# Start-up and first-image reordering of a GroupNorm plus attention kernel: weight folding, the first normalisation split by column half, PE warm-up matmuls, and a separate first softmax schedule

A Trainium2 kernel in raw Bass, reviewed for correctness before it was run.

## The reference

~~~python
import numpy as np
import jax
import jax.numpy as jnp
def _softmax(x, axis=-1):
    return jax.nn.softmax(x, axis=axis)
def _gelu(x):
    return jax.nn.gelu(x, approximate=True)
def _silu(x):
    return jax.nn.silu(x)
def _sigmoid(x):
    return jax.nn.sigmoid(x)
def _layernorm(x, axis=-1, eps=1e-5):
    m = jnp.mean(x, axis=axis, keepdims=True)
    v = jnp.var(x, axis=axis, keepdims=True)
    return (x - m) / jnp.sqrt(v + eps)
def _scatter_add(tgt, idx, src, axis=0):
    return tgt.at[idx].add(src)
def _segment_sum(src, seg, n):
    return jax.ops.segment_sum(src, seg, n)
kernel_name = 'mk_conv_preact_d1_conv_nhwc256_868303'
def setup_inputs(seed: int = 0):
    np.random.seed(seed)
    _w = jnp.asarray
    def _rec_inputs():
        import jax
        import jax.numpy as jnp
        _gk = jax.random.key(seed)
        x = 7.22e-05 + 1 * jax.random.normal(jax.random.fold_in(_gk, 1), (32, 32, 32, 256), jnp.float32)
        return x
    x = _rec_inputs()
    def _L0_conv_setup():
        import jax, jax.numpy as jnp
        import numpy as np
        C = 256
        key = jax.random.key(seed)
        ks = jax.random.split(key, 9)
        B, H, W = (32, 32, 32)
        s = C ** (-0.5)
        inputs = jax.random.normal(ks[0], (B, H, W, C), jnp.float32)
        Wq = jax.random.normal(ks[1], (C, C), jnp.float32) * s
        Wk = jax.random.normal(ks[2], (C, C), jnp.float32) * s
        Wv = jax.random.normal(ks[3], (C, C), jnp.float32) * s
        Wo = jax.random.normal(ks[4], (C, C), jnp.float32) * s
        bq = jnp.zeros((C,), jnp.float32)
        bk = jnp.zeros((C,), jnp.float32)
        bv = jnp.zeros((C,), jnp.float32)
        bo = jnp.zeros((C,), jnp.float32)
        return {'inputs': inputs, 'Wq': Wq, 'bq': bq, 'Wk': Wk, 'bk': bk, 'Wv': Wv, 'bv': bv, 'Wo': Wo, 'bo': bo}
    _L0_conv_all = _L0_conv_setup()
    _L0_conv_in = {k: v for k, v in _L0_conv_all.items() if k in ('Wq', 'bq', 'Wk', 'bk', 'Wv', 'bv', 'Wo', 'bo', )}
    del _L0_conv_all
    return {
        "x": x,
        "L0_conv_Wq": _L0_conv_in["Wq"],
        "L0_conv_bq": _L0_conv_in["bq"],
        "L0_conv_Wk": _L0_conv_in["Wk"],
        "L0_conv_bk": _L0_conv_in["bk"],
        "L0_conv_Wv": _L0_conv_in["Wv"],
        "L0_conv_bv": _L0_conv_in["bv"],
        "L0_conv_Wo": _L0_conv_in["Wo"],
        "L0_conv_bo": _L0_conv_in["bo"],
    }
def reference(x, L0_conv_Wq, L0_conv_bq, L0_conv_Wk, L0_conv_bk, L0_conv_Wv, L0_conv_bv, L0_conv_Wo, L0_conv_bo):
    import jax
    import jax.numpy as jnp
    def _L0_conv_ref(inputs, Wq, bq, Wk, bk, Wv, bv, Wo, bo):
        import jax, jax.numpy as jnp
        import numpy as np
        C = 256
        B, H, W, c = inputs.shape
        scale = jnp.float32(c) ** (-0.5)
        x = inputs.reshape(B, H * W, c)
        q = x @ Wq + bq
        k = x @ Wk + bk
        v = x @ Wv + bv
        scores = jnp.einsum('bnc,bmc->bnm', q, k) * scale
        attn = jax.nn.softmax(scores, axis=-1)
        attended = jnp.einsum('bnm,bmc->bnc', attn, v)
        out = attended @ Wo + bo
        return out.reshape(B, H, W, c)
    def _gn(v, G=32, eps=1e-5):
        B_, H_, W_, C_ = v.shape
        g = v.reshape(B_, H_, W_, G, C_ // G)
        m = jnp.mean(g, axis=(1, 2, 4), keepdims=True)
        s = jnp.var(g, axis=(1, 2, 4), keepdims=True)
        return ((g - m) / jnp.sqrt(s + eps)).reshape(v.shape)
    def _ln_c(v, eps=1e-6):
        m = jnp.mean(v, axis=-1, keepdims=True)
        s = jnp.var(v, axis=-1, keepdims=True)
        return (v - m) / jnp.sqrt(s + eps)
    def _ln_t(v, eps=1e-5):
        m = jnp.mean(v, axis=-1, keepdims=True)
        s = jnp.var(v, axis=-1, keepdims=True)
        return (v - m) / jnp.sqrt(s + eps)
    def _to_tokens(v):
        B_, H_, W_, C_ = v.shape
        return v.reshape(B_, H_ * W_, C_)
    def _from_tokens(t, like):
        return t.reshape(like.shape)
    x = x + _L0_conv_ref(_gn(x), L0_conv_Wq, L0_conv_bq, L0_conv_Wk, L0_conv_bk, L0_conv_Wv, L0_conv_bv, L0_conv_Wo, L0_conv_bo)
    return x
_drawn_inputs = setup_inputs
def setup_inputs(seed=0):
    import zlib
    import numpy as np
    out = dict(_drawn_inputs(seed))
    spreads = {'L0_conv_bq': (0.0, 0.8),
     'L0_conv_bk': (0.0, 0.8),
     'L0_conv_bv': (0.0, 0.1),
     'L0_conv_bo': (0.0, 0.1)}
    factors = {}
    for name, (base, spread) in spreads.items():
        noise = np.random.default_rng([zlib.crc32(name.encode()), seed]).standard_normal(out[name].shape)
        drawn = base * np.exp(spread * noise) if base else spread * noise
        out[name] = jnp.asarray(drawn.astype(out[name].dtype))
    for name, factor in factors.items():
        out[name] = (out[name] * factor).astype(out[name].dtype)
    return out
~~~

## The kernel before

This version passed the check below.

~~~python
from contextlib import ExitStack
import concourse.bass as bass
from concourse import mybir
F32 = mybir.dt.float32
F32R = mybir.dt.float32r
ALU = mybir.AluOpType
ACT = mybir.ActivationFunctionType
AX_X = mybir.AxisListType.X
P = 128
GROUPS = 32
EPS = 1e-5
def attention_kernel(nc, x, x_turned, wq, bq, wk, bk, wv, bv, wo, bo, out):
    B, H, W, C = x.shape
    N = H * W
    T = N // P
    K = C // P
    CH = 2
    Q = N // CH
    TQ = Q // P
    GC = C // GROUPS
    PIECE = 2
    NP = T // PIECE
    SQ = 32
    NQ = P // SQ
    NG = SQ // GC
    QB = Q // SQ
    SB = 4
    VC = C + 2
    SCALE = float(C) ** -0.5
    x_v = x.rearrange("b h w c -> b (h w) c").rearrange("b (p t) c -> b p t c", t=T)
    out_v = out.rearrange("b h w c -> b (h w) c").rearrange("b (p t) c -> b p t c", t=T)
    with ExitStack() as ctx:
        def sb(name, shape, dt=F32):
            return ctx.enter_context(nc.sbuf_tensor(name, shape, dt))
        def sem(name):
            return ctx.enter_context(nc.semaphore(name))
        def banks(name, n):
            return [ctx.enter_context(nc.psum_tensor(f"{name}{i}", [P, 512], F32)) for i in range(n)]
        ps_s = banks("ps_s", SB)
        ps_o = banks("ps_o", TQ)
        ps_g = [ps_o[0], ps_o[1], ps_s[2], ps_s[3]]
        ps_turn = [ps_o[0], ps_o[1], ps_s[2]]
        ps_a, ps_vo, ps_gb, ps_ob = ps_s[0], ps_s[1], ps_s[3], ps_o[3]
        ident = sb("ident", [P, P])
        ones = sb("ones", [P, P])
        minus_half = sb("minus_half", [P, NG])
        a_hi = sb("a_hi", [P, K, C], F32R)
        a_lo = sb("a_lo", [P, K, C], F32R)
        vo_hi = sb("vo_hi", [P, K, C], F32R)
        vo_lo = sb("vo_lo", [P, K, C], F32R)
        g_bias = sb("g_bias", [P, K])
        out_bias = sb("out_bias", [P, C])
        x_t = sb("x_t", [P, K, N])
        h_hi = sb("h_hi", [P, K, N], F32R)
        h_lo = sb("h_lo", [P, K, N], F32R)
        g_hi = sb("g_hi", [P, K, N], F32R)
        g_lo = sb("g_lo", [P, K, N], F32R)
        v_hi = sb("v_hi", [P, T, VC], F32R)
        v_lo = sb("v_lo", [P, T, C], F32R)
        bn_parts = sb("bn_parts", [P, K, 2, 6])
        chan = sb("chan", [P, 2, SQ])
        chan_turned = sb("chan_turned", [P, 2, SQ])
        mean_sum = sb("mean_sum", [P, NG])
        dev = sb("dev", [P, NG, GC])
        dev2 = sb("dev2", [P, NG, GC])
        spread = sb("spread", [P, NG, GC])
        var_sum = sb("var_sum", [P, NG])
        g_var = sb("g_var", [P, NG])
        group_stats = sb("group_stats", [P, 2, NG])
        norm = sb("norm", [P, 2, SQ])
        s_buf = [sb(f"s_buf{c}", [P, T, Q]) for c in range(CH)]
        p_hi = [sb(f"p_hi{c}", [P, T, Q], F32R) for c in range(CH)]
        p_lo = [sb(f"p_lo{c}", [P, T, Q], F32R) for c in range(CH)]
        top2 = sb("top2", [P, 2, Q])
        top_turned = sb("top_turned", [P, Q])
        part_max = sb("part_max", [P, QB])
        parts = sb("parts", [SQ, NQ, QB])
        query_max = sb("query_max", [P, QB])
        row_max = sb("row_max", [P, Q])
        rden = sb("rden", [P, T])
        o_buf = [sb(f"o_buf{c}", [P, TQ, C]) for c in range(CH)]
        raw = s_buf[1][:, 0:4, :].rearrange("p w (k n) -> p w k n", k=K)
        turned = s_buf[1][:, 4:7, :].rearrange("p w (k n) -> p w k n", k=K)
        tail = s_buf[1][:, 7, :]
        bq_col, bv_col = tail[:, 0:K], tail[:, K:2 * K]
        bo_row = tail[0:1, 8:8 + C]
        bv_wide = o_buf[1][:, 0, 0:K * P].rearrange("p (k n) -> p k n", k=K)
        wqk_in = sem("wqk_in")
        wvo_in = sem("wvo_in")
        const_step = sem("const_step")
        w_turned_ps = sem("w_turned_ps")
        w_turned = sem("w_turned")
        bv_ready = sem("bv_ready")
        fold_ps = sem("fold_ps")
        fold_hi = sem("fold_hi")
        fold_done = sem("fold_done")
        x_copied = [sem(f"x_copied{c}") for c in range(CH)]
        xt_landed = [sem(f"xt_landed{k}") for k in range(K)]
        bn_done = sem("bn_done")
        chan_done = sem("chan_done")
        chan_turned_done = sem("chan_turned_done")
        mean_step = sem("mean_step")
        spread_step = sem("spread_step")
        var_done = sem("var_done")
        rstd_done = sem("rstd_done")
        norm_done = sem("norm_done")
        h_done = sem("h_done")
        h_hi_done = sem("h_hi_done")
        h_lo_done = sem("h_lo_done")
        g_ps = sem("g_ps")
        g_hi_done = sem("g_hi_done")
        g_lo_done = sem("g_lo_done")
        v_ps = sem("v_ps")
        v_hi_done = sem("v_hi_done")
        v_lo_done = sem("v_lo_done")
        s_ps = sem("s_ps")
        s_out = sem("s_out")
        top_step = sem("top_step")
        top_turned_done = sem("top_turned_done")
        part_max_done = sem("part_max_done")
        parts_gathered = sem("parts_gathered")
        query_max_done = sem("query_max_done")
        row_max_done = sem("row_max_done")
        diff_done = sem("diff_done")
        p_hi_done = sem("p_hi_done")
        p_done = sem("p_done")
        p_lo_done = sem("p_lo_done")
        o_ps = sem("o_ps")
        rden_done = sem("rden_done")
        o_out = sem("o_out")
        stored = [sem(f"stored{c}") for c in range(CH)]
        block = ctx.enter_context(nc.Block())
        def after(eng, semaphore, value):
            if not isinstance(value, int) or value > 0:
                eng.wait_ge(semaphore, value)
        def nothing(*_):
            pass
        def images(eng, body):
            body(0, True, False)
            with eng.Fori(1, B - 1) as b:
                body(b, False, False)
            body(B - 1, False, True)
        @block.sync
        def _(sp):
            def load_turned(b):
                after(sp, h_lo_done, b * 2)
                for k in range(K):
                    sp.dma_start(x_t[:, k, :], x_turned[b, k * P:(k + 1) * P, :]).then_inc(xt_landed[k], 16)
            def residual(b, c):
                after(sp, x_copied[c], b * 16)
                sp.dma_start(out_v[b, :, c * TQ:(c + 1) * TQ, :],
                             x_v[b, :, c * TQ:(c + 1) * TQ, :]).then_inc(x_copied[c], 16)
            def load_weight(n, w, landed):
                sp.dma_start(raw[:, n, :, :], w.rearrange("(k p) n -> p k n", p=P)).then_inc(landed, 16)
            load_weight(0, wq, wqk_in)
            load_weight(1, wk, wqk_in)
            with nc.allow_non_contiguous_dma(reason="a short vector, once"):
                sp.dma_start(bq_col, bq.rearrange("(k p) -> p k", p=P)).then_inc(wqk_in, 16)
            load_turned(0)
            load_weight(2, wv, wvo_in)
            load_weight(3, wo, wvo_in)
            with nc.allow_non_contiguous_dma(reason="a short vector, once"):
                sp.dma_start(bv_col, bv.rearrange("(k p) -> p k", p=P)).then_inc(wvo_in, 16)
            sp.dma_start(bo_row, bo.rearrange("(a n) -> a n", a=1)).then_inc(wvo_in, 16)
            residual(0, 0)
            residual(0, 1)
            def body(b, first, last):
                if not last:
                    load_turned(b + 1)
                    residual(b + 1, 0)
                    residual(b + 1, 1)
            images(sp, body)
            after(sp, x_copied[0], 16 * B)
            after(sp, x_copied[1], 16 * B)
            after(sp, stored[0], 16 * B)
            after(sp, stored[1], 16 * B)
        @block.gpsimd
        def _(pool):
            pool.memset(ident[:], 0.0).then_inc(const_step, 1)
            pool.memset(chan[:], 0.0).then_inc(const_step, 1)
            pool.memset(ones[:], 1.0).then_inc(const_step, 1)
            pool.memset(minus_half[:], -0.5).then_inc(const_step, 1)
            pool.memset(v_hi[:, :, C:C + 1].bitcast(F32), 1.0).then_inc(const_step, 1)
            pool.memset(v_hi[:, :, C + 1:VC].bitcast(F32), 0.0).then_inc(const_step, 1)
            pool.wait_ge(const_step, 6)
            pool.affine_select(out=ident[:], in_=ident[:], compare_op=ALU.not_equal, fill=1.0, base=0,
                               pattern=[[-1, P]], channel_multiplier=1).then_inc(const_step, 1)
            def store(b, c):
                after(pool, x_copied[c], b * 16 + 16)
                after(pool, o_out, b * 8 + (4 * c + 4))
                pool.dma_start(out_v[b, :, c * TQ:(c + 1) * TQ, :], o_buf[c][:],
                               accum_op=ALU.add).then_inc(stored[c], 16)
            def inverse_std(b):
                pool.wait_ge(var_done, b + 1)
                pool.tensor_tensor(group_stats[:, 1, :], g_var[:], minus_half[:], ALU.pow).then_inc(rstd_done, 1)
            inverse_std(0)
            def body(b, first, last):
                if not first:
                    store(b - 1, 1)
                if not last:
                    inverse_std(b + 1)
                store(b, 0)
            images(pool, body)
            store(B - 1, 1)
        @block.scalar
        def _(act):
            def h_parts(b):
                after(act, s_ps, b * 16)
                for k in range(K):
                    act.wait_ge(h_done, b * 2 + (k + 1))
                    nc.scalar.activation(h_hi[:, k, :], x_t[:, k, :], ACT.Copy).then_inc(h_hi_done, 1)
            def g_part(b, i):
                act.wait_ge(g_ps, b * 4 + (i + 1))
                c, k = i // 2, i % 2
                nc.scalar.activation(g_hi[:, k, c * Q:(c + 1) * Q], ps_g[i][:], ACT.Identity,
                                     bias=g_bias[:, k:k + 1]).then_inc(g_hi_done, 1)
            def v_part(b, i):
                act.wait_ge(v_ps, b * 4 + (i + 1))
                nc.scalar.activation(v_hi[:, 2 * i:2 * i + 2, 0:C], ps_g[i][:].rearrange("p (t n) -> p t n", t=2),
                                     ACT.Copy).then_inc(v_hi_done, 1)
            def scores_out(b, c, m):
                after(act, p_lo_done, b * 8 + (4 * c + m // PIECE + 1 - 8))
                act.wait_ge(s_ps, b * 16 + (8 * c + m + 1))
                nc.scalar.activation(s_buf[c][:, m, :], ps_s[(8 * c + m) % SB][:], ACT.Copy).then_inc(s_out, 1)
            def exponentials_hi(b, c, i):
                rows = slice(i * PIECE, (i + 1) * PIECE)
                if i == 0:
                    after(act, o_ps, b * 8 + (4 * c + 4 - 8))
                act.wait_ge(diff_done, b * 8 + (4 * c + i + 1))
                nc.scalar.activation(p_hi[c][:, rows, :], s_buf[c][:, rows, :], ACT.Exp,
                                     scale=SCALE).then_inc(p_hi_done, 1)
            def exponentials(b, c, i):
                piece = s_buf[c][:, i * PIECE:(i + 1) * PIECE, :]
                nc.scalar.activation(piece, piece, ACT.Exp, scale=SCALE).then_inc(p_done, 1)
            act.wait_ge(fold_ps, 1)
            nc.scalar.activation(a_hi[:], ps_a[:].rearrange("p (k n) -> p k n", k=K), ACT.Copy).then_inc(fold_hi, 1)
            h_parts(0)
            act.wait_ge(fold_ps, 3)
            nc.scalar.activation(vo_hi[:], ps_vo[:].rearrange("p (k n) -> p k n", k=K), ACT.Copy).then_inc(fold_hi, 1)
            act.wait_ge(fold_done, 2)
            for i in range(4):
                g_part(0, i)
            def softmax_beside(b, c, project):
                for i in range(NP - 1):
                    exponentials_hi(b, c, i)
                    if i == 1:
                        project(2)
                    exponentials(b, c, i)
                    if i == 0:
                        project(0)
                        project(1)
                    elif i == 1:
                        project(3)
            def last_exponentials(b, c):
                exponentials_hi(b, c, NP - 1)
                exponentials(b, c, NP - 1)
            def body(b, first, last):
                scores_out(b, 0, 0)
                if not first:
                    last_exponentials(b - 1, 1)
                for m in range(1, T):
                    scores_out(b, 0, m)
                if first:
                    for i in range(4):
                        v_part(b, i)
                softmax_beside(b, 0, nothing if first else (lambda i: v_part(b, i)))
                scores_out(b, 1, 0)
                last_exponentials(b, 0)
                for m in range(1, T):
                    scores_out(b, 1, m)
                if not last:
                    h_parts(b + 1)
                softmax_beside(b, 1, nothing if last else (lambda i: g_part(b + 1, i)))
            images(act, body)
            last_exponentials(B - 1, 1)
        @block.vector
        def _(dve):
            def channel_stats(b):
                for i in range(4):
                    h, k = i // 2, i % 2
                    if h == 0:
                        dve.wait_ge(xt_landed[k], b * 16 + 16)
                    nc.vector.bn_stats(bn_parts[:, k, h, :], x_t[:, k, h * Q:(h + 1) * Q]).then_inc(bn_done, 1)
            def channel_sums(b):
                for k in range(K):
                    nc.vector.bn_aggr(chan[:, :, k], bn_parts[:, k, :, :]).then_inc(chan_done, 1)
            def by_group(buf):
                return buf[:].unsqueeze(2).broadcast_to([P, NG, GC])
            def group_means(b):
                dve.wait_ge(chan_done, b * 2 + 2)
                nc.vector.transpose(chan_turned[:].rearrange("p s c -> p (s c)"),
                                    chan[:].rearrange("p s c -> p (s c)")).then_inc(chan_turned_done, 1)
                dve.wait_ge(chan_turned_done, b + 1)
                nc.vector.tensor_reduce(mean_sum[:], chan_turned[:, 0, :].rearrange("p (g c) -> p g c", c=GC), AX_X,
                                        ALU.add).then_inc(mean_step, 1)
            def group_spread(b):
                dve.wait_ge(mean_step, b * 2 + 1)
                nc.vector.scalar_tensor_tensor(out=dev[:], in0=by_group(mean_sum), scalar=-1.0 / GC,
                                               in1=chan_turned[:, 0, :].rearrange("p (g c) -> p g c", c=GC),
                                               op0=ALU.mult, op1=ALU.add).then_inc(spread_step, 1)
                nc.vector.tensor_scalar(group_stats[:, 0, :], mean_sum[:], 1.0 / GC, None,
                                        ALU.mult).then_inc(mean_step, 1)
                dve.wait_ge(spread_step, b * 4 + 1)
                nc.vector.tensor_tensor(dev2[:], dev[:], dev[:], ALU.mult).then_inc(spread_step, 1)
                dve.wait_ge(spread_step, b * 4 + 2)
                nc.vector.tensor_tensor(spread[:], chan_turned[:, 1, :].rearrange("p (g c) -> p g c", c=GC), dev2[:],
                                        ALU.add).then_inc(spread_step, 1)
            def group_variance(b):
                dve.wait_ge(spread_step, b * 4 + 3)
                nc.vector.tensor_reduce(var_sum[:], spread[:], AX_X, ALU.add).then_inc(spread_step, 1)
                dve.wait_ge(spread_step, b * 4 + 4)
                nc.vector.tensor_scalar(g_var[:], var_sum[:], 1.0 / GC, EPS, ALU.mult, ALU.add).then_inc(var_done, 1)
            def turn_back(b):
                dve.wait_ge(mean_step, b * 2 + 2)
                dve.wait_ge(rstd_done, b + 1)
                nc.vector.transpose(norm[:].rearrange("p s (g c) -> p (s g) c", c=GC),
                                    group_stats[:].rearrange("p s g -> p (s g)").unsqueeze(2)
                                    .broadcast_to([P, 2 * NG, GC])).then_inc(norm_done, 1)
            def normalise(b):
                dve.wait_ge(norm_done, b + 1)
                for k in range(K):
                    nc.vector.tensor_scalar(x_t[:, k, :], x_t[:, k, :], norm[:, 0, k:k + 1], norm[:, 1, k:k + 1],
                                            ALU.subtract, ALU.mult).then_inc(h_done, 1)
            def h_rest(b, k):
                dve.wait_ge(h_hi_done, b * 2 + (k + 1))
                nc.vector.tensor_tensor(h_lo[:, k, :], x_t[:, k, :], h_hi[:, k, :].bitcast(F32),
                                        ALU.subtract).then_inc(h_lo_done, 1)
            def g_rest(b, i):
                c, k = i // 2, i % 2
                cols = slice(c * Q, (c + 1) * Q)
                dve.wait_ge(g_hi_done, b * 4 + (i + 1))
                nc.vector.scalar_tensor_tensor(out=g_lo[:, k, cols], in0=ps_g[i][:], scalar=g_bias[:, k:k + 1],
                                               in1=g_hi[:, k, cols].bitcast(F32), op0=ALU.add,
                                               op1=ALU.subtract).then_inc(g_lo_done, 1)
            def v_rest(b, i):
                dve.wait_ge(v_hi_done, b * 4 + (i + 1))
                nc.vector.tensor_tensor(v_lo[:, 2 * i:2 * i + 2, :], ps_g[i][:].rearrange("p (t n) -> p t n", t=2),
                                        v_hi[:, 2 * i:2 * i + 2, 0:C].bitcast(F32), ALU.subtract).then_inc(v_lo_done, 1)
            def maxima(b, c, step):
                s, top = s_buf[c], top2[:, 0, :]
                left, right, to, tiles = ((s[:, 0:2, :], s[:, 2:4, :], top2[:], 4),
                                          (top2[:], s[:, 4:6, :], top2[:], 6),
                                          (top, top2[:, 1, :], top, 6),
                                          (top, s[:, 6, :], top, 7),
                                          (top, s[:, 7, :], top, 8))[step]
                if step:
                    dve.wait_ge(top_step, b * 10 + (5 * c + step))
                dve.wait_ge(s_out, b * 16 + (8 * c + tiles))
                nc.vector.tensor_tensor(to, left, right, ALU.max).then_inc(top_step, 1)
            def part_maxima(b, c):
                dve.wait_ge(top_step, b * 10 + (5 * c + 5))
                nc.vector.transpose(top_turned[:], top2[:, 0, :]).then_inc(top_turned_done, 1)
                dve.wait_ge(top_turned_done, b * 2 + (c + 1))
                nc.vector.tensor_reduce(part_max[:], top_turned[:].rearrange("p (i k) -> p i k", k=SQ), AX_X,
                                        ALU.max).then_inc(part_max_done, 1)
            def query_maxima(b, c):
                dve.wait_ge(part_max_done, b * 2 + (c + 1))
                for a in range(NQ):
                    nc.vector.tensor_copy(parts[:, a, :], part_max[a * SQ:(a + 1) * SQ, :]).then_inc(parts_gathered, 1)
                dve.wait_ge(parts_gathered, (b * 2 + (c + 1)) * NQ)
                for a in range(NQ):
                    nc.vector.tensor_reduce(query_max[a * SQ:(a + 1) * SQ, :], parts[:].rearrange("p a i -> p i a"),
                                            AX_X, ALU.max).then_inc(query_max_done, 1)
            def row_maxima(b, c):
                dve.wait_ge(query_max_done, (b * 2 + (c + 1)) * NQ)
                nc.vector.transpose(row_max[:].rearrange("p (i k) -> p i k", k=SQ),
                                    query_max[:].unsqueeze(2).broadcast_to([P, QB, SQ])).then_inc(row_max_done, 1)
            def difference(b, c, i):
                piece = s_buf[c][:, i * PIECE:(i + 1) * PIECE, :]
                if i == 0:
                    dve.wait_ge(row_max_done, b * 2 + (c + 1))
                nc.vector.tensor_tensor(piece, piece, row_max[:].unsqueeze(1).broadcast_to([P, PIECE, Q]),
                                        ALU.subtract).then_inc(diff_done, 1)
            def p_rest(b, c, i):
                rows = slice(i * PIECE, (i + 1) * PIECE)
                if i == 0:
                    after(dve, o_ps, b * 8 + (4 * c + 4 - 8))
                dve.wait_ge(p_done, b * 8 + (4 * c + i + 1))
                nc.vector.tensor_tensor(p_lo[c][:, rows, :], s_buf[c][:, rows, :], p_hi[c][:, rows, :].bitcast(F32),
                                        ALU.subtract).then_inc(p_lo_done, 1)
            def finish(b, c, j):
                t = c * TQ + j
                dve.wait_ge(o_ps, b * 8 + (4 * c + j + 1))
                nc.vector.reciprocal(rden[:, t:t + 1], ps_o[j][:, C:C + 1]).then_inc(rden_done, 1)
                if j == 0:
                    dve.wait_ge(fold_done, 4)
                    after(dve, stored[c], b * 16)
                dve.wait_ge(rden_done, b * 8 + (4 * c + j + 1))
                nc.vector.scalar_tensor_tensor(out=o_buf[c][:, j, :], in0=ps_o[j][:, 0:C], scalar=rden[:, t:t + 1],
                                               in1=out_bias[:], op0=ALU.mult, op1=ALU.add).then_inc(o_out, 1)
            def turned_out(n):
                dve.wait_ge(w_turned_ps, n + 1)
                nc.vector.tensor_copy(turned[:, n, :, :],
                                      ps_turn[n][:].rearrange("p (k n) -> p k n", k=K)).then_inc(w_turned, 1)
            def fold_rest(n, hi, lo, ps):
                dve.wait_ge(fold_hi, n + 1)
                nc.vector.tensor_tensor(lo[:], ps[:].rearrange("p (k n) -> p k n", k=K),
                                        hi[:].bitcast(F32), ALU.subtract).then_inc(fold_done, 1)
            turned_out(0)
            turned_out(1)
            channel_stats(0)
            dve.wait_ge(const_step, 7)
            dve.wait_ge(bn_done, 4)
            channel_sums(0)
            fold_rest(0, a_hi, a_lo, ps_a)
            dve.wait_ge(fold_ps, 2)
            nc.vector.tensor_copy(g_bias[:], ps_gb[:, 0:K]).then_inc(fold_done, 1)
            group_means(0)
            group_spread(0)
            group_variance(0)
            turned_out(2)
            dve.wait_ge(wvo_in, 16 * 4)
            dve.wait_ge(const_step, 7)
            for j in range(K):
                nc.vector.tensor_scalar(bv_wide[:, j, :], ones[:], bv_col[:, j:j + 1], None, ALU.mult).then_inc(bv_ready, 1)
            turn_back(0)
            normalise(0)
            for k in range(K):
                h_rest(0, k)
            fold_rest(1, vo_hi, vo_lo, ps_vo)
            dve.wait_ge(fold_ps, 4)
            nc.vector.tensor_copy(out_bias[:], ps_ob[:, 0:C]).then_inc(fold_done, 1)
            for i in range(4):
                g_rest(0, i)
            def softmax_beside(b, c, finish_tile, h_next, project, next_stats, next_sums):
                part_maxima(b, c)
                finish_tile(0)
                query_maxima(b, c)
                finish_tile(1)
                row_maxima(b, c)
                h_next(0)
                h_next(1)
                difference(b, c, 0)
                difference(b, c, 1)
                finish_tile(2)
                difference(b, c, 2)
                next_stats()
                project(0)
                next_sums()
                finish_tile(3)
                project(1)
                p_rest(b, c, 0)
                project(2)
                difference(b, c, 3)
                project(3)
                p_rest(b, c, 1)
                p_rest(b, c, 2)
                p_rest(b, c, 3)
            def body(b, first, last):
                def next_stats():
                    channel_stats(b + 1)
                    dve.wait_ge(bn_done, b * 4 + 8)
                for step in range(5):
                    maxima(b, 0, step)
                if first:
                    next_stats()
                    for i in range(4):
                        v_rest(b, i)
                    channel_sums(b + 1)
                    softmax_beside(b, 0, nothing, nothing, nothing, nothing, nothing)
                elif last:
                    softmax_beside(b, 0, lambda j: finish(b - 1, 1, j), nothing, lambda i: v_rest(b, i),
                                   nothing, nothing)
                else:
                    softmax_beside(b, 0, lambda j: finish(b - 1, 1, j), nothing, lambda i: v_rest(b, i),
                                   next_stats, lambda: channel_sums(b + 1))
                if not last:
                    group_means(b + 1)
                    group_spread(b + 1)
                maxima(b, 1, 0)
                if not last:
                    group_variance(b + 1)
                maxima(b, 1, 1)
                if not last:
                    turn_back(b + 1)
                maxima(b, 1, 2)
                if not last:
                    normalise(b + 1)
                maxima(b, 1, 3)
                maxima(b, 1, 4)
                softmax_beside(b, 1, lambda j: finish(b, 0, j), nothing if last else (lambda k: h_rest(b + 1, k)),
                               nothing if last else (lambda i: g_rest(b + 1, i)), nothing, nothing)
            images(dve, body)
            for j in range(TQ):
                finish(B - 1, 1, j)
        @block.tensor
        def _(pe):
            def product(ps, pairs, sem_done, start=True, stop=True):
                for n, (stationary, moving) in enumerate(pairs):
                    last = nc.tensor.matmul(ps, stationary, moving, start=start and n == 0,
                                            stop=stop and n == len(pairs) - 1)
                if sem_done is not None:
                    last.then_inc(sem_done, 1)
            wq_t, wk_t, wv_t = (turned[:, n, :, :] for n in range(3))
            wo_sb = raw[:, 3, :, :]
            def turn_weight(n):
                for j in range(K):
                    for k in range(K):
                        last = nc.tensor.transpose(ps_turn[n][:, j * C + k * P:j * C + (k + 1) * P],
                                                   raw[:, n, k, j * P:(j + 1) * P], ident[:])
                last.then_inc(w_turned_ps, 1)
            def fold(ps, left_t, right):
                for k in range(K):
                    product(ps[:, k * C:(k + 1) * C],
                            [(left_t[:, j, k * P:(k + 1) * P], right[:, j, :]) for j in range(K)],
                            fold_ps if k == K - 1 else None)
            def project_g(b):
                pe.wait_ge(h_hi_done, b * 2 + 2)
                pe.wait_ge(h_lo_done, b * 2 + 2)
                for i in range(4):
                    c, k = i // 2, i % 2
                    if i < 2:
                        after(pe, o_out, b * 8 + (i + 1 - 8))
                    elif i == 2:
                        after(pe, s_out, b * 16)
                    rows, cols = slice(k * P, (k + 1) * P), slice(c * Q, (c + 1) * Q)
                    product(ps_g[i][:], [(a[:, kk, rows], h[:, kk, cols]) for kk in range(K)
                                             for a, h in ((a_hi, h_hi), (a_hi, h_lo), (a_lo, h_hi))], g_ps)
            def project_v(b):
                for i in range(4):
                    if i < 2:
                        after(pe, o_out, b * 8 + (i + 1 - 4))
                    elif i == 2:
                        pe.wait_ge(s_out, b * 16 + 8)
                    for tt in range(2):
                        cols = slice((2 * i + tt) * P, (2 * i + tt + 1) * P)
                        product(ps_g[i][:, tt * C:(tt + 1) * C],
                                [(h[:, kk, cols], w[:, kk, :]) for kk in range(K)
                                 for h, w in ((h_hi, vo_hi), (h_hi, vo_lo), (h_lo, vo_hi))],
                                v_ps if tt == 1 else None)
            def scores(b, c, m):
                if m == 0:
                    pe.wait_ge(g_lo_done, b * 4 + (2 * c + 2))
                if m in (2, 3):
                    pe.wait_ge(v_lo_done if c else g_lo_done, b * 4 + (m + 1))
                after(pe, s_out, b * 16 + (8 * c + m + 1 - SB))
                rows, cols = slice(m * P, (m + 1) * P), slice(c * Q, (c + 1) * Q)
                product(ps_s[(8 * c + m) % SB][:], [(h[:, kk, rows], g[:, kk, cols]) for kk in range(K)
                                                    for h, g in ((h_hi, g_hi), (h_hi, g_lo), (h_lo, g_hi))], s_ps)
            def attend(b, c, j):
                if j == 0:
                    pe.wait_ge(v_lo_done, b * 4 + 4)
                if j >= 2:
                    after(pe, o_out, b * 8 + (4 * c + j + 1 - 4))
                ps, cols = ps_o[j], slice(j * P, (j + 1) * P)
                for m in range(T):
                    if j == 0 and m % PIECE == 0:
                        pe.wait_ge(p_lo_done, b * 8 + (4 * c + m // PIECE + 1))
                    nc.tensor.matmul(ps[:, 0:VC], p_hi[c][:, m, cols], v_hi[:, m, :], start=m == 0, stop=False)
                    nc.tensor.matmul(ps[:, 0:C], p_hi[c][:, m, cols], v_lo[:, m, :], start=False, stop=False)
                    last = nc.tensor.matmul(ps[:, 0:VC], p_lo[c][:, m, cols], v_hi[:, m, :], start=False,
                                            stop=m == T - 1)
                last.then_inc(o_ps, 1)
            pe.wait_ge(wqk_in, 16 * 3)
            pe.wait_ge(const_step, 7)
            turn_weight(0)
            turn_weight(1)
            pe.wait_ge(w_turned, 2)
            fold(ps_a, wq_t, wk_t)
            for k in range(K):
                product(ps_gb[:, k:k + 1], [(wk_t[:, j, k * P:(k + 1) * P], bq_col[:, j:j + 1]) for j in range(K)],
                        fold_ps if k == K - 1 else None)
            pe.wait_ge(wvo_in, 16 * 4)
            turn_weight(2)
            pe.wait_ge(w_turned, 3)
            fold(ps_vo, wv_t, wo_sb)
            pe.wait_ge(bv_ready, K)
            product(ps_ob[:, 0:C], [(bv_wide[:, j, :], wo_sb[:, j, :]) for j in range(K)]
                    + [(ones[0:1, :], bo_row)], fold_ps)
            pe.wait_ge(fold_done, 2)
            project_g(0)
            pe.wait_ge(fold_done, 4)
            def body(b, first, last):
                for m in range(T):
                    scores(b, 0, m)
                if not first:
                    for j in range(TQ):
                        attend(b - 1, 1, j)
                project_v(b)
                for m in range(T):
                    scores(b, 1, m)
                for j in range(TQ):
                    attend(b, 0, j)
                if not last:
                    project_g(b + 1)
            images(pe, body)
            for j in range(TQ):
                attend(B - 1, 1, j)
_INS = ['x'] + [f'L0_conv_{n}' for n in ('Wq', 'bq', 'Wk', 'bk', 'Wv', 'bv', 'Wo', 'bo')]
_OUTS = [((32, 32, 32, 256), 'float32')]
def kernel(**inputs):
    import numpy as _np
    import concourse.bacc as _bacc
    from concourse import mybir as _mybir
    from concourse.bass_utils import run_bass_kernel_spmd as _run
    nc = _bacc.Bacc("TRN2", target_bir_lowering=False, num_devices=1)
    arrays, args = {}, []
    for name in _INS:
        a = _np.ascontiguousarray(inputs[name])
        arrays[f"in_{name}_dram"] = a
        args.append(nc.dram_tensor(f"in_{name}_dram", a.shape, _mybir.dt.from_np(a.dtype), kind="ExternalInput").ap())
    for i, (shape, dtype) in enumerate(_OUTS):
        dt = _mybir.dt.from_np(_np.dtype(dtype))
        args.append(nc.dram_tensor(f"out_{i}_dram", shape, dt, kind="ExternalOutput").ap())
    B, H, W, C = arrays["in_x_dram"].shape
    x_turned = arrays["in_x_dram"].reshape(B, P, H * W // P, C).transpose(0, 3, 2, 1).reshape(B, C, H * W)
    arrays["in_x_turned_dram"] = _np.ascontiguousarray(x_turned)
    turned = nc.dram_tensor("in_x_turned_dram", x_turned.shape, _mybir.dt.float32, kind="ExternalInput").ap()
    attention_kernel(nc, args[0], turned, *args[1:])
    r = _run(nc, [arrays], core_ids=[0])
    got = tuple(r.results[0][f"out_{i}_dram"] for i in range(len(_OUTS)))
    return got[0]
~~~

## The change

The change shortens the stretch before the steady loop. Image 0 is loaded ahead of the weights, the weight-transpose evacuations move from VectorE to ScalarE, and dummy matmuls keep TensorE busy while the DMAs land. The first normalised image is produced in column halves, so the G projection's dependency is split the same way. In image 0, the statistics and normalisation of image 1 move in among the first maxima, and the second chunk's score evacuations interleave with the first chunk's exponentials.

~~~diff
--- before.py
+++ after.py
@@ -39,9 +39,9 @@
         ps_s = banks("ps_s", SB)
         ps_o = banks("ps_o", TQ)
         ps_g = [ps_o[0], ps_o[1], ps_s[2], ps_s[3]]
         ps_turn = [ps_o[0], ps_o[1], ps_s[2]]
-        ps_a, ps_vo, ps_gb, ps_ob = ps_s[0], ps_s[1], ps_s[3], ps_o[3]
+        ps_a, ps_vo, ps_gb, ps_ob, ps_idle = ps_s[0], ps_s[1], ps_s[3], ps_o[3], ps_o[2]
         ident = sb("ident", [P, P])
         ones = sb("ones", [P, P])
         minus_half = sb("minus_half", [P, NG])
         a_hi = sb("a_hi", [P, K, C], F32R)
@@ -85,8 +85,10 @@
         bq_col, bv_col = tail[:, 0:K], tail[:, K:2 * K]
         bo_row = tail[0:1, 8:8 + C]
         bv_wide = o_buf[1][:, 0, 0:K * P].rearrange("p (k n) -> p k n", k=K)
         wqk_in = sem("wqk_in")
+        bq_in = sem("bq_in")
+        bias_in = sem("bias_in")
         wvo_in = sem("wvo_in")
         const_step = sem("const_step")
         w_turned_ps = sem("w_turned_ps")
         w_turned = sem("w_turned")
@@ -103,8 +105,11 @@
         spread_step = sem("spread_step")
         var_done = sem("var_done")
         rstd_done = sem("rstd_done")
         norm_done = sem("norm_done")
+        first_h = sem("first_h")
+        first_h_hi = sem("first_h_hi")
+        first_h_lo = sem("first_h_lo")
         h_done = sem("h_done")
         h_hi_done = sem("h_hi_done")
         h_lo_done = sem("h_lo_done")
         g_ps = sem("g_ps")
@@ -151,18 +156,17 @@
                 sp.dma_start(out_v[b, :, c * TQ:(c + 1) * TQ, :],
                              x_v[b, :, c * TQ:(c + 1) * TQ, :]).then_inc(x_copied[c], 16)
             def load_weight(n, w, landed):
                 sp.dma_start(raw[:, n, :, :], w.rearrange("(k p) n -> p k n", p=P)).then_inc(landed, 16)
+            load_turned(0)
             load_weight(0, wq, wqk_in)
             load_weight(1, wk, wqk_in)
-            with nc.allow_non_contiguous_dma(reason="a short vector, once"):
-                sp.dma_start(bq_col, bq.rearrange("(k p) -> p k", p=P)).then_inc(wqk_in, 16)
-            load_turned(0)
             load_weight(2, wv, wvo_in)
             load_weight(3, wo, wvo_in)
-            with nc.allow_non_contiguous_dma(reason="a short vector, once"):
-                sp.dma_start(bv_col, bv.rearrange("(k p) -> p k", p=P)).then_inc(wvo_in, 16)
-            sp.dma_start(bo_row, bo.rearrange("(a n) -> a n", a=1)).then_inc(wvo_in, 16)
+            with nc.allow_non_contiguous_dma(reason="two short vectors, once"):
+                sp.dma_start(bq_col, bq.rearrange("(k p) -> p k", p=P)).then_inc(bq_in, 16)
+                sp.dma_start(bv_col, bv.rearrange("(k p) -> p k", p=P)).then_inc(bias_in, 16)
+            sp.dma_start(bo_row, bo.rearrange("(a n) -> a n", a=1)).then_inc(bias_in, 16)
             residual(0, 0)
             residual(0, 1)
             def body(b, first, last):
                 if not last:
@@ -204,12 +208,16 @@
             store(B - 1, 1)
         @block.scalar
         def _(act):
             def h_parts(b):
-                after(act, s_ps, b * 16)
+                act.wait_ge(s_ps, b * 16)
                 for k in range(K):
                     act.wait_ge(h_done, b * 2 + (k + 1))
                     nc.scalar.activation(h_hi[:, k, :], x_t[:, k, :], ACT.Copy).then_inc(h_hi_done, 1)
+            def first_h_part(k, c, ready, done):
+                act.wait_ge(ready, k + 1)
+                cols = slice(c * Q, (c + 1) * Q)
+                nc.scalar.activation(h_hi[:, k, cols], x_t[:, k, cols], ACT.Copy).then_inc(done, 1)
             def g_part(b, i):
                 act.wait_ge(g_ps, b * 4 + (i + 1))
                 c, k = i // 2, i % 2
                 nc.scalar.activation(g_hi[:, k, c * Q:(c + 1) * Q], ps_g[i][:], ACT.Identity,
@@ -231,13 +239,24 @@
                                      scale=SCALE).then_inc(p_hi_done, 1)
             def exponentials(b, c, i):
                 piece = s_buf[c][:, i * PIECE:(i + 1) * PIECE, :]
                 nc.scalar.activation(piece, piece, ACT.Exp, scale=SCALE).then_inc(p_done, 1)
-            act.wait_ge(fold_ps, 1)
-            nc.scalar.activation(a_hi[:], ps_a[:].rearrange("p (k n) -> p k n", k=K), ACT.Copy).then_inc(fold_hi, 1)
-            h_parts(0)
-            act.wait_ge(fold_ps, 3)
-            nc.scalar.activation(vo_hi[:], ps_vo[:].rearrange("p (k n) -> p k n", k=K), ACT.Copy).then_inc(fold_hi, 1)
+            def turned_out(n):
+                act.wait_ge(w_turned_ps, n + 1)
+                nc.scalar.activation(turned[:, n, :, :], ps_turn[n][:].rearrange("p (k n) -> p k n", k=K),
+                                     ACT.Copy).then_inc(w_turned, 1)
+            def fold_first(hi, ps, value):
+                act.wait_ge(fold_ps, value)
+                nc.scalar.activation(hi[:], ps[:].rearrange("p (k n) -> p k n", k=K), ACT.Copy).then_inc(fold_hi, 1)
+            turned_out(0)
+            turned_out(1)
+            turned_out(2)
+            first_h_part(0, 0, first_h, first_h_hi)
+            first_h_part(1, 0, first_h, first_h_hi)
+            fold_first(a_hi, ps_a, 1)
+            first_h_part(0, 1, h_done, h_hi_done)
+            first_h_part(1, 1, h_done, h_hi_done)
+            fold_first(vo_hi, ps_vo, 3)
             act.wait_ge(fold_done, 2)
             for i in range(4):
                 g_part(0, i)
             def softmax_beside(b, c, project):
@@ -253,22 +272,38 @@
                         project(3)
             def last_exponentials(b, c):
                 exponentials_hi(b, c, NP - 1)
                 exponentials(b, c, NP - 1)
+            def first_softmax():
+                for i in range(4):
+                    v_part(0, i)
+                exponentials_hi(0, 0, 0)
+                scores_out(0, 1, 0)
+                exponentials(0, 0, 0)
+                scores_out(0, 1, 1)
+                exponentials_hi(0, 0, 1)
+                scores_out(0, 1, 2)
+                exponentials(0, 0, 1)
+                scores_out(0, 1, 3)
+                for i in (2, 3):
+                    exponentials_hi(0, 0, i)
+                    exponentials(0, 0, i)
+                for m in range(4, T):
+                    scores_out(0, 1, m)
             def body(b, first, last):
                 scores_out(b, 0, 0)
                 if not first:
                     last_exponentials(b - 1, 1)
                 for m in range(1, T):
                     scores_out(b, 0, m)
                 if first:
-                    for i in range(4):
-                        v_part(b, i)
-                softmax_beside(b, 0, nothing if first else (lambda i: v_part(b, i)))
-                scores_out(b, 1, 0)
-                last_exponentials(b, 0)
-                for m in range(1, T):
-                    scores_out(b, 1, m)
+                    first_softmax()
+                else:
+                    softmax_beside(b, 0, lambda i: v_part(b, i))
+                    scores_out(b, 1, 0)
+                    last_exponentials(b, 0)
+                    for m in range(1, T):
+                        scores_out(b, 1, m)
                 if not last:
                     h_parts(b + 1)
                 softmax_beside(b, 1, nothing if last else (lambda i: g_part(b + 1, i)))
             images(act, body)
@@ -320,8 +355,17 @@
                 dve.wait_ge(norm_done, b + 1)
                 for k in range(K):
                     nc.vector.tensor_scalar(x_t[:, k, :], x_t[:, k, :], norm[:, 0, k:k + 1], norm[:, 1, k:k + 1],
                                             ALU.subtract, ALU.mult).then_inc(h_done, 1)
+            def first_normalise(k, c, done):
+                cols = slice(c * Q, (c + 1) * Q)
+                nc.vector.tensor_scalar(x_t[:, k, cols], x_t[:, k, cols], norm[:, 0, k:k + 1], norm[:, 1, k:k + 1],
+                                        ALU.subtract, ALU.mult).then_inc(done, 1)
+            def first_h_rest(k, c, ready, done):
+                cols = slice(c * Q, (c + 1) * Q)
+                dve.wait_ge(ready, k + 1)
+                nc.vector.tensor_tensor(h_lo[:, k, cols], x_t[:, k, cols], h_hi[:, k, cols].bitcast(F32),
+                                        ALU.subtract).then_inc(done, 1)
             def h_rest(b, k):
                 dve.wait_ge(h_hi_done, b * 2 + (k + 1))
                 nc.vector.tensor_tensor(h_lo[:, k, :], x_t[:, k, :], h_hi[:, k, :].bitcast(F32),
                                         ALU.subtract).then_inc(h_lo_done, 1)
@@ -387,42 +431,68 @@
                     after(dve, stored[c], b * 16)
                 dve.wait_ge(rden_done, b * 8 + (4 * c + j + 1))
                 nc.vector.scalar_tensor_tensor(out=o_buf[c][:, j, :], in0=ps_o[j][:, 0:C], scalar=rden[:, t:t + 1],
                                                in1=out_bias[:], op0=ALU.mult, op1=ALU.add).then_inc(o_out, 1)
-            def turned_out(n):
-                dve.wait_ge(w_turned_ps, n + 1)
-                nc.vector.tensor_copy(turned[:, n, :, :],
-                                      ps_turn[n][:].rearrange("p (k n) -> p k n", k=K)).then_inc(w_turned, 1)
             def fold_rest(n, hi, lo, ps):
                 dve.wait_ge(fold_hi, n + 1)
                 nc.vector.tensor_tensor(lo[:], ps[:].rearrange("p (k n) -> p k n", k=K),
                                         hi[:].bitcast(F32), ALU.subtract).then_inc(fold_done, 1)
-            turned_out(0)
-            turned_out(1)
             channel_stats(0)
             dve.wait_ge(const_step, 7)
             dve.wait_ge(bn_done, 4)
             channel_sums(0)
-            fold_rest(0, a_hi, a_lo, ps_a)
-            dve.wait_ge(fold_ps, 2)
-            nc.vector.tensor_copy(g_bias[:], ps_gb[:, 0:K]).then_inc(fold_done, 1)
             group_means(0)
             group_spread(0)
             group_variance(0)
-            turned_out(2)
-            dve.wait_ge(wvo_in, 16 * 4)
-            dve.wait_ge(const_step, 7)
+            dve.wait_ge(bias_in, 16 * 2)
             for j in range(K):
                 nc.vector.tensor_scalar(bv_wide[:, j, :], ones[:], bv_col[:, j:j + 1], None, ALU.mult).then_inc(bv_ready, 1)
             turn_back(0)
-            normalise(0)
-            for k in range(K):
-                h_rest(0, k)
+            dve.wait_ge(norm_done, 1)
+            first_normalise(0, 0, first_h)
+            first_normalise(1, 0, first_h)
+            first_normalise(0, 1, h_done)
+            first_normalise(1, 1, h_done)
+            first_h_rest(0, 0, first_h_hi, first_h_lo)
+            first_h_rest(1, 0, first_h_hi, first_h_lo)
+            fold_rest(0, a_hi, a_lo, ps_a)
+            first_h_rest(0, 1, h_hi_done, h_lo_done)
+            first_h_rest(1, 1, h_hi_done, h_lo_done)
+            dve.wait_ge(fold_ps, 2)
+            nc.vector.tensor_copy(g_bias[:], ps_gb[:, 0:K]).then_inc(fold_done, 1)
             fold_rest(1, vo_hi, vo_lo, ps_vo)
             dve.wait_ge(fold_ps, 4)
             nc.vector.tensor_copy(out_bias[:], ps_ob[:, 0:C]).then_inc(fold_done, 1)
             for i in range(4):
                 g_rest(0, i)
+            def second_stats():
+                channel_stats(1)
+                dve.wait_ge(bn_done, 8)
+                channel_sums(1)
+                group_means(1)
+                group_spread(1)
+                maxima(0, 0, 0)
+                group_variance(1)
+                maxima(0, 0, 1)
+                turn_back(1)
+                maxima(0, 0, 2)
+                normalise(1)
+                maxima(0, 0, 3)
+                maxima(0, 0, 4)
+            def first_softmax():
+                part_maxima(0, 0)
+                query_maxima(0, 0)
+                row_maxima(0, 0)
+                difference(0, 0, 0)
+                for i in range(4):
+                    v_rest(0, i)
+                difference(0, 0, 1)
+                p_rest(0, 0, 0)
+                difference(0, 0, 2)
+                p_rest(0, 0, 1)
+                difference(0, 0, 3)
+                p_rest(0, 0, 2)
+                p_rest(0, 0, 3)
             def softmax_beside(b, c, finish_tile, h_next, project, next_stats, next_sums):
                 part_maxima(b, c)
                 finish_tile(0)
                 query_maxima(b, c)
@@ -449,33 +519,31 @@
             def body(b, first, last):
                 def next_stats():
                     channel_stats(b + 1)
                     dve.wait_ge(bn_done, b * 4 + 8)
-                for step in range(5):
-                    maxima(b, 0, step)
                 if first:
-                    next_stats()
-                    for i in range(4):
-                        v_rest(b, i)
-                    channel_sums(b + 1)
-                    softmax_beside(b, 0, nothing, nothing, nothing, nothing, nothing)
-                elif last:
+                    second_stats()
+                    first_softmax()
+                else:
+                    for step in range(5):
+                        maxima(b, 0, step)
+                if last:
                     softmax_beside(b, 0, lambda j: finish(b - 1, 1, j), nothing, lambda i: v_rest(b, i),
                                    nothing, nothing)
-                else:
+                elif not first:
                     softmax_beside(b, 0, lambda j: finish(b - 1, 1, j), nothing, lambda i: v_rest(b, i),
                                    next_stats, lambda: channel_sums(b + 1))
-                if not last:
+                if not first and not last:
                     group_means(b + 1)
                     group_spread(b + 1)
                 maxima(b, 1, 0)
-                if not last:
+                if not first and not last:
                     group_variance(b + 1)
                 maxima(b, 1, 1)
-                if not last:
+                if not first and not last:
                     turn_back(b + 1)
                 maxima(b, 1, 2)
-                if not last:
+                if not first and not last:
                     normalise(b + 1)
                 maxima(b, 1, 3)
                 maxima(b, 1, 4)
                 softmax_beside(b, 1, lambda j: finish(b, 0, j), nothing if last else (lambda k: h_rest(b + 1, k)),
@@ -503,13 +571,20 @@
                 for k in range(K):
                     product(ps[:, k * C:(k + 1) * C],
                             [(left_t[:, j, k * P:(k + 1) * P], right[:, j, :]) for j in range(K)],
                             fold_ps if k == K - 1 else None)
-            def project_g(b):
-                pe.wait_ge(h_hi_done, b * 2 + 2)
-                pe.wait_ge(h_lo_done, b * 2 + 2)
+            def project_g(b, first=False):
+                if first:
+                    pe.wait_ge(first_h_hi, 2)
+                    pe.wait_ge(first_h_lo, 2)
+                else:
+                    pe.wait_ge(h_hi_done, b * 2 + 2)
+                    pe.wait_ge(h_lo_done, b * 2 + 2)
                 for i in range(4):
                     c, k = i // 2, i % 2
+                    if first and i == 2:
+                        pe.wait_ge(h_hi_done, 2)
+                        pe.wait_ge(h_lo_done, 2)
                     if i < 2:
                         after(pe, o_out, b * 8 + (i + 1 - 8))
                     elif i == 2:
                         after(pe, s_out, b * 16)
@@ -550,26 +625,29 @@
                     nc.tensor.matmul(ps[:, 0:C], p_hi[c][:, m, cols], v_lo[:, m, :], start=False, stop=False)
                     last = nc.tensor.matmul(ps[:, 0:VC], p_lo[c][:, m, cols], v_hi[:, m, :], start=False,
                                             stop=m == T - 1)
                 last.then_inc(o_ps, 1)
-            pe.wait_ge(wqk_in, 16 * 3)
             pe.wait_ge(const_step, 7)
+            for _ in range(22):
+                nc.tensor.matmul(ps_idle[:, 0:P], ident[:], ones[:], start=True, stop=True)
+            pe.wait_ge(wqk_in, 16 * 2)
             turn_weight(0)
             turn_weight(1)
+            pe.wait_ge(wvo_in, 16 * 2)
+            turn_weight(2)
             pe.wait_ge(w_turned, 2)
             fold(ps_a, wq_t, wk_t)
+            pe.wait_ge(bq_in, 16)
             for k in range(K):
                 product(ps_gb[:, k:k + 1], [(wk_t[:, j, k * P:(k + 1) * P], bq_col[:, j:j + 1]) for j in range(K)],
                         fold_ps if k == K - 1 else None)
-            pe.wait_ge(wvo_in, 16 * 4)
-            turn_weight(2)
             pe.wait_ge(w_turned, 3)
             fold(ps_vo, wv_t, wo_sb)
             pe.wait_ge(bv_ready, K)
             product(ps_ob[:, 0:C], [(bv_wide[:, j, :], wo_sb[:, j, :]) for j in range(K)]
                     + [(ones[0:1, :], bo_row)], fold_ps)
             pe.wait_ge(fold_done, 2)
-            project_g(0)
+            project_g(0, True)
             pe.wait_ge(fold_done, 4)
             def body(b, first, last):
                 for m in range(T):
                     scores(b, 0, m)
~~~

## The check

The check is the build for the chip, then a run in the instruction-level simulator with its race detector on. The run must end, and the outputs must be finite and agree with the reference within bounds. The ways it can end:

A. it passes
B. a data race: two accesses to the same memory (SBUF, PSUM or DRAM) that nothing orders, a PSUM bank conflict among them
C. a semaphore race: a wait that different increments can meet, or an increment or clear that is not ordered with a wait and can change what the wait sees
D. deadlock or hang: instructions wait on each other for ever, whether the build finds the cycle, the simulator stops, or the run times out
E. NaN or inf turns up in an output or on the way
F. wrong values: finite, but they differ from the reference by more than the check allows
G. a read of memory that was never written or still holds another tile's data, or an access out of bounds
H. the build refuses the kernel: no space, an operand or instruction that the hardware rules do not allow, or a check of the builder such as low-precision accumulation
I. the chip stops the program with an error

## The review, before the run

**Start-up semaphores.** `wqk_in` now receives two DMAs and PE waits for `16 * 2`. `wvo_in` also receives two, and PE waits for 32. `bq_in` receives one, and PE waits for 16. `bias_in` receives two (bv and bo), and DVE waits for 32. Every shared DMA semaphore is waited on only at its full total. `bo_row` is read by PE without a direct wait, but `pe.wait_ge(bv_ready, K)` follows DVE's wait on `bias_in`, so it is ordered.

**Transposes on ScalarE.** PE issues turns 0, 1 and 2 into ps_o[0], ps_o[1] and ps_s[2] before it waits for `w_turned` 2. ACT's three `turned_out` calls therefore cannot block PE. The V fold waits for `w_turned` 3, which also frees ps_s[2] before `project_g` writes it. `ps_idle` is ps_o[2]. No engine reads it before `attend(0, 0, 2)` restarts it with `start`, and `ident` and `ones` are ready at `const_step` 7.

**Split first image.**
- `first_h` counts to 2, and `h_done` then counts to 2. `first_h_hi`/`first_h_lo` and `h_hi_done`/`h_lo_done` also reach 2 each, so image 1 still starts from the base `b * 2`.
- `first_h_rest` re-reads the DVE-written `x_t`. The chain `first_h` → ACT → `first_h_hi` orders it, and `h_done`/`h_hi_done` do the same for the second half.
- `project_g(0, True)` uses columns 0–511 for i = 0, 1, and waits for `h_hi_done` and `h_lo_done` 2 before i = 2.
- `load_turned(1)` waits for `h_lo_done` 2. That is DVE's last read of `x_t`, and ACT's reads come before it.

**Start-up cycle check.** DVE reaches `bv_ready` without needing PE. ACT's order is h(0,0), h(1,0), `a_hi`, h(0,1), h(1,1), `vo_hi`. DVE consumes in the matching order. `fold_ps` runs 1 to 4 and `fold_done` 1 to 4 as before. ps_s[3], holding the G bias, is read before `fold_done` 2. ps_s[0], ps_s[1] and ps_o[3] are read before `fold_done` 4. PE waits for both values before it reuses those banks.

**Scratch inside s_buf[1].** raw, turned and tail are overwritten by `scores_out(0, 1, m)`, which now runs earlier. It needs `s_ps` ≥ 9, raised by PE after every fold. PE had by then waited, directly or through DVE, on every load into that region.

**First softmax, the place deserving least trust.**
- ACT runs v 0–3, exp_hi 0, out 8, exp 0, out 9, exp_hi 1, out 10, exp 1, out 11, pieces 2 and 3, then out 12–15.
- DVE runs diff 0, v_rest 0–3, diff 1, p_rest 0, diff 2, p_rest 1, diff 3, p_rest 2, p_rest 3.
- Output 10 needs PE's `scores(0, 1, 2)`, which needs `v_lo_done` 3. DVE supplies that after diff 0 with no further ACT work.
- exp_hi 2 needs diff 2, behind p_rest 0, which needs `p_done` 1, already issued. exp_hi 3 needs diff 3, behind p_rest 1, which needs `p_done` 2, also already issued.
- Outputs 12–15 need PE's `s_out` waits of 9–12, which outputs 8–11 satisfy. There is no cycle.
- `s_out`, `diff_done` and `p_done` stay monotonic in the index their waits assume.
- ps_s[2] and ps_s[3] hold V until `v_lo_done` 3 and 4, so no bank is touched by two engines at once.

**Early statistics for image 1.** `second_stats` uses `bn_done` 8, `chan_done` 4, `spread_step` 5–8, `mean_step` 3 and 4, and `var_done` 2. Pool's `inverse_std(1)` precedes its `store(0, 0)`, so `rstd_done` 2 arrives. `h_hi` and `h_lo` of image 0 stay protected, because `h_parts(1)` waits for `s_ps` 16. The body skips these steps when `first`, so nothing is done twice.

**Loop bodies.** The middle and last images keep their old sequence. `act.wait_ge(s_ps, b * 16)` is now reached only with b ≥ 1.

**Build and numerics.** There are five extra semaphores and no new SBUF or PSUM. The ACT copies are fp32 and match the form already used for scores. Shapes `[P, 2, 256]` agree on both sides.

A 93%, B 2%, C 1%, D 2%, E 0.3%, F 0.7%, G 0.5%, H 0.4%, I 0.1%

Forecast: A

## The result

The version passed the check.

## An earlier try

An earlier version of this change failed with a semaphore race:

~~~text
SemaphoreRace: PE (I-1270) waits for semaphore $102 wvo_in >= 32, which can be met by SP (I-56) (incremented it to 16), SP (I-57) (incremented it to 32) and also by SP (I-59) (incremented it to 48), SP (I-60) (incremented it to 64): on hardware the wait may pass after either.
~~~

From that version to this one:

~~~diff
--- before.py
+++ after.py
@@ -87,6 +87,7 @@
         bv_wide = o_buf[1][:, 0, 0:K * P].rearrange("p (k n) -> p k n", k=K)
         wqk_in = sem("wqk_in")
         bq_in = sem("bq_in")
+        bias_in = sem("bias_in")
         wvo_in = sem("wvo_in")
         const_step = sem("const_step")
         w_turned_ps = sem("w_turned_ps")
@@ -163,8 +164,8 @@
             load_weight(3, wo, wvo_in)
             with nc.allow_non_contiguous_dma(reason="two short vectors, once"):
                 sp.dma_start(bq_col, bq.rearrange("(k p) -> p k", p=P)).then_inc(bq_in, 16)
-                sp.dma_start(bv_col, bv.rearrange("(k p) -> p k", p=P)).then_inc(wvo_in, 16)
-            sp.dma_start(bo_row, bo.rearrange("(a n) -> a n", a=1)).then_inc(wvo_in, 16)
+                sp.dma_start(bv_col, bv.rearrange("(k p) -> p k", p=P)).then_inc(bias_in, 16)
+            sp.dma_start(bo_row, bo.rearrange("(a n) -> a n", a=1)).then_inc(bias_in, 16)
             residual(0, 0)
             residual(0, 1)
             def body(b, first, last):
@@ -442,7 +443,7 @@
             group_means(0)
             group_spread(0)
             group_variance(0)
-            dve.wait_ge(wvo_in, 16 * 4)
+            dve.wait_ge(bias_in, 16 * 2)
             for j in range(K):
                 nc.vector.tensor_scalar(bv_wide[:, j, :], ones[:], bv_col[:, j:j + 1], None, ALU.mult).then_inc(bv_ready, 1)
             turn_back(0)
~~~

## Which parts matter

Each of these was run through the same check:

- the change without its part at lines 155 to 239 (from `load_weight(0, wq, wqk_in)`) of the kernel before: failed with a semaphore race ("SemaphoreRace: PE (I-1251) waits for semaphore $100 wqk_in >= 32, which can be met by SP (I-52) (incremented it to 16), SP (I-53) (incremented it to 32) and also by SP (I-53) (incremented it to 32), SP (I-54) (incremented it to 48): on hardware the wait may pass after either.")
- the change without its part at lines 507 to 571 (from `def project_g(b):`) of the kernel before: deadlocked ("DeadlockException: Deadlock detected! / simulate(): machine quiescent with 27 timeline(s) still parked — deadlock: /   core 0 I-121: parked on SemWait { wait: SyncWait { sync_type: semaphore, id: 120, ant_name: Some("var_done"), wait_mode: sem_ge_imm, wait_value: Some(2), wait_reg: None }, receive_overhead_ns: 35 }")

## Why

**DMA semaphores.** This is the one place the runs decide. In the earlier try `wvo_in` took four DMAs: wv, wo, bv and bo. PE waited for 32 ahead of `turn_weight(2)`, and DVE waited for 64. The detector refused it: "PE (I-1270) waits for semaphore $102 wvo_in >= 32, which can be met by" the increments to 16 and 32 "and also by" those to 48 and 64.

The DMAs are issued in the right order, but their completions are not ordered. The Trainium skill, "DMA: Bandwidth & Descriptors", states that engines post their increments independently and that a shared semaphore can fill from a later DMA. A total of 32 could therefore include increments posted for bv while wo is still landing.

The passing version gives bv and bo their own `bias_in`, so `pe.wait_ge(wvo_in, 16 * 2)` and `dve.wait_ge(bias_in, 16 * 2)` each name the full total. `bo_row` has no direct wait on PE. `pe.wait_ge(bv_ready, K)` stands after DVE's `bias_in` wait and covers it.

**The wait and the issue list must change together.**
- Without the part at lines 155 to 239, SP still adds wq, wk and bq to `wqk_in`, which totals 48, while PE waits for 32. The same race is reported on `wqk_in`.
- Without the part at lines 507 to 571, PE's first start-up wait is the old `pe.wait_ge(wqk_in, 16 * 3)`, while SP's stream adds only 32.
  - On ACT, `turned_out(0)` stands first and needs `turn_weight(0)`, which stands after that PE wait.
  - On DVE, `first_h_rest(0, 0, ...)` needs ACT's first half, which stands after `turned_out(2)`. `group_variance(1)` stands later on DVE.
  - On Pool, `inverse_std(1)` opens the first body and waits for `var_done` 2, which is the parked wait that was printed.
  - So this is a count that never arrives, not a cycle. PE's own parked line does not appear in the printed text, so this chain is read from the code.

**Split first image.** The first halves count on `first_h`, `first_h_hi` and `first_h_lo`, and the second halves on the old semaphores. The old ones therefore end image 0 at 2, and image 1's waits at 3 and 4 keep their meaning. Putting all four halves on `h_hi_done` would bring it to 4 and satisfy those waits during image 0 (not run). `load_turned(1)` waits for `h_lo_done` 2, the last read of `x_t` in DVE order.

**First softmax.** On ACT, `scores_out(0, 1, 2)` stands before `exponentials(0, 0, 1)`. On PE, `scores(0, 1, 2)` waits for `v_lo_done` 3. On DVE, the four `v_rest` calls stand right after `difference(0, 0, 0)`, ahead of every `p_rest`, so PE is released.

Had `v_rest` stood after `p_rest(0, 0, 1)`, DVE would wait for `p_done` 2 behind that ACT copy, the copy for PE, and PE for `v_rest`: a closed cycle (not run).

**Scratch in `s_buf[1]`.** `scores_out(0, 1, 0)` overwrites the raw weights only after `s_ps` 9. PE raises that count after all folds and after every start-up load was waited for, directly or through DVE.

**PSUM.** Turns 0 to 2 use three different banks, and PE waits for `w_turned` 3 before the V fold. `ps_idle` is `ps_o[2]`, which nobody reads until `attend` restarts it with `start=m == 0`.

**Not settled.** No run left out the early statistics, the new softmax order or the warm-up matmuls alone, and no timing is shown. In DVE order, `fold_done` 2 stands after all four `first_h_rest` calls. PE waits for it before `project_g(0, True)`, so the split waits inside that function may gain nothing.

## On a chip

The pass does not show whether the 22 warm-up matmuls speed anything up. The Trainium skill, "TensorE: Matmul & The Clock Gate", describes a free-running activity window, so the effect can vary from run to run. No run on a chip is shown, so numerical agreement there is also open.

## The review in hindsight

The forecast was right. The deciding step was the start-up count: "Every shared DMA semaphore is waited on only at its full total." That is exactly the property the earlier try lacked on `wvo_in`, and that the first left-out run lacked on `wqk_in`. The review also traced the indirect cover for `bo_row` through `bv_ready`, which the split into `bias_in` depends on.

The other strong step was listing the ACT and DVE orders of the first softmax side by side and checking that output 10 is released by `v_rest` "with no further ACT work". The runs do not test that step separately, but it matches the code.

No real flaw shows. The review did not remark that `fold_done` 2 comes after the second halves on DVE, which makes the half-image waits in `project_g` nearly redundant. That concerns speed and not the check.

## What to carry to other kernels

When a wait on a DMA semaphore is moved earlier or its value lowered, list every DMA that increments that semaphore. The wait is safe at the full total of the increments that may have been issued by then, so a DMA meant for a later wait needs its own semaphore, even if it is issued last, unless it is issued only after the earlier wait has been met, as `load_turned(b + 1)` is on `xt_landed`, or only after the increments that the earlier wait counts are known to have landed, as `residual(b + 1, c)` is on `x_copied`. Change the increments and the waits as one set: here the missing issue side gave a race, and the missing wait side gave a deadlock whose printed line lay on a different semaphore from the one that fell short.
